# A change to a kernel

A Trainium2 kernel in raw Bass. Each change is traced through the code before it is run; then its result is given, and at the end why.

## The inputs

The reference program's inputs, by name, type and shape:

~~~text
x: float32 [2, 1024, 2048]
ctx_4096: float32 [2, 2048, 2048]
g_xattn: float32 [1]
g_ffn: float32 [1]
L0_xattn_x1_scale: float32 [1]
L0_xattn_x1_zp: float32 [1]
L0_xattn_x2_scale: float32 [1]
L0_xattn_x2_zp: float32 [1]
L0_ffn_U: float32 [2048, 512]
L0_ffn_S: float32 [512]
L0_ffn_V: float32 [2048, 512]
~~~

## The kernel

This version passes the check below. Parts that the changes do not touch are left out, as marked.

~~~python
import concourse.bass as bass
from concourse import mybir
from contextlib import ExitStack
def gated_block_program(nc, x, ctx_in, params, U_t, S, V, out):
    f32, bf16, f16 = mybir.dt.float32, mybir.dt.bfloat16, mybir.dt.float16
    i32, u8 = mybir.dt.int32, mybir.dt.uint8
    ALU, ACT, AX = mybir.AluOpType, mybir.ActivationFunctionType, mybir.AxisListType
    P = 128
    NB, SEQ, D = x.shape
    RANK = V.shape[1]
    KT = D // P
    RT = RANK // P
    W = 512
    HW = 1024
    NQ = D // W
    TB = SEQ // P
    NT = NB * TB
    CK = 2
    CQ = KT // CK
    CB = NQ * CQ
    R = 4
    G = 3
    NST = 10
    CG = 4
    GW = P // CG
    H_PE = (5, 6, 7)
    X_PE = TB - 1
    NU8 = 8
    EPS = 1e-5
    MAGIC = 1.5 * 2.0 ** 23
    XS = 2.0 ** 9
    WS = 2.0 ** 14
    HS = 2.0 ** -15
    x_rows = x.rearrange("b s d -> (b s) d")
    out_rows = out.rearrange("b s d -> (b s) d")
    ctx_k = ctx_in.rearrange("b (k p) n -> b p k n", p=P)
    V_k = V.rearrange("(k p) r -> p k r", p=P)
    U_r = U_t.rearrange("(r p) o -> p r o", p=P)
    es = ExitStack()
    with es:
        def sb(name, shape, dt):
            return es.enter_context(nc.sbuf_tensor(name, shape, dt))
        def sem(name):
            return es.enter_context(nc.semaphore(name))
        q2 = sb("q2", [P, NQ, KT, W], bf16)
        v_hl = sb("v_hl", [P, KT, 2, W], f16)
        u_hl = sb("u_hl", [P, NQ, RT, 2, W], f16)
        ring = sb("ring", [P, R, D], f32)
        corr = sb("corr", [P, D], f32)
        qn = sb("qn", [P, D], bf16)
        qT = sb("qT", [P, 2, KT, P], bf16)
        xn = sb("xn", [P, HW], f32)
        xs = sb("xs", [P, 2, 2, HW], f16)
        xT = sb("xT", [P, 2, 2, KT // 2, P], f16)
        hbuf = sb("hbuf", [P, 2, 2 * RT, P], f16)
        stage = sb("stage", [P, 2, CK, W], f32)
        u8r = sb("u8r", [P, NU8, CK * W], u8)
        ident_b = sb("ident_b", [P, P], bf16)
        ones_f = sb("ones_f", [P, P], f32)
        ones_b = sb("ones_b", [P, P], bf16)
        par = sb("par", [P, 6 + RT], f32)
        const = sb("const", [P, 24], f32)
        st1 = sb("st1", [P, NQ, 6], f32)
        st2 = sb("st2", [P, R, NQ, 6], f32)
        ln1 = sb("ln1", [P, 2, 10], f32)
        ln2 = sb("ln2", [P, 2, 10], f32)
        r1p = sb("r1p", [P, R, NQ], f32)
        bvec = sb("bvec", [P, R, 2], f32)
        ssq = sb("ssq", [P, 8 + 2 * NQ], f32)
        wsc = sb("wsc", [P, 4, 1 + NQ], f32)
        us_scale = sb("us_scale", [P, NQ, RT], f32)
        cy = sb("cy", [P, NQ], f32)
        bank = [es.enter_context(nc.psum_tensor(f"bank{i}", [P, W], f32)) for i in range(8)]
        hs, hT = hbuf[:, 0, :, :], hbuf[:, 1, :, :]
        x_u8 = qn[:, HW:D].bitcast(u8)
        s_all = corr[:, 3 * W:3 * W + RANK]
        v_raw = u_hl[:, :, :, :, :].rearrange("p n r a w -> p (n r) (a w)").bitcast(f32)
        junk = hT.rearrange("p k w -> p (k w)").bitcast(bf16)
        flat2 = lambda a: a.rearrange("p a w -> p (a w)")
        v_room = v_hl[:, :, :, :].rearrange("p k a w -> p k (a w)").bitcast(f32)
        q2_room = q2[:, :, :, :].rearrange("p n k w -> p n (k w)").bitcast(f32)\
            .rearrange("p n (s a w) -> p n s a w", s=4, a=CK)
        stages = [v_room[:, CK * i:CK * i + CK, :] for i in range(8)] + [stage[:, i, :, :] for i in range(2)]
        xT_q = lambda g: xT[:, g, :, :, :].rearrange("p a k w -> p (a k) w").bitcast(bf16)
        q_in = {0: qT[:, 1, :, :], 1: xT_q(0), 2: xT_q(1)}
        qT_of = lambda t: q_in[t] if t < G else qT[:, (t + 1) % 2, :, :]
        hT_of = lambda u: hT if u < NT - 1 else qT[:, 1, 0:2 * RT, :].bitcast(f16)
        u_homes = [(qn[:, :].bitcast(f32), flat2(qT[:, 1, :, :]).bitcast(f32)),
                   (flat2(v_raw[:, 3 * NQ:3 * NQ + 2, :]), flat2(v_raw[:, 3 * NQ + 2:KT, :])),
                   (flat2(stage[:, 0, :, :]), flat2(stage[:, 1, :, :])),
                   (flat2(u8r[:, 0:4, :]).bitcast(f32), flat2(u8r[:, 4:8, :]).bitcast(f32))]
        u_half = lambda n, i: u_homes[n][i]
        u_raw = lambda n, r: u_homes[n][r // 2][:, r % 2 * W:(r % 2 + 1) * W]
        (C_R1, C_R2, C_C1, C_C2, C_NC1, C_NC2, _, C_F2, C_TG1, C_TG2, C_AF1, C_AF2, C_A, C_AFF,
         C_SMAX, C_SMIN, C_TV, C_EPS, C_WARM) = [const[:, i:i + 1] for i in range(19)]
        C_R, C_C, C_NC, C_F, C_TG, C_AF = [const[:, i:i + 2] for i in range(0, 12, 2)]
        P_S1, P_S2, P_Z1, P_Z2 = [par[:, i:i + 1] for i in range(4)]
        P_S, P_Z, P_G, s_col = par[:, 0:2], par[:, 2:4], par[:, 4:6], par[:, 6:6 + RT]
        par_in = sem("par_in")
        x_in = [[sem(f"x_in{i}_{n}") for n in range(NQ)] for i in range(R)]
# ... lines 101 to 113 left out
        ident_free = sem("ident_free")
        y_stored = [[sem(f"y_stored{i}_{n}") for n in range(NQ)] for i in range(R)]
        setup_ready = sem("setup_ready")
        ident_ready = sem("ident_ready")
        tanh_ready = sem("tanh_ready")
        small = sem("small")
        ratio_ready = sem("ratio_ready")
        centre_ready = sem("centre_ready")
        const_ready = sem("const_ready")
        smax_ready = sem("smax_ready")
        ctx_u8 = sem("ctx_u8")
        ctx_u8_dve = sem("ctx_u8_dve")
        ctx_u8_pool = sem("ctx_u8_pool")
        q2_pool = sem("q2_pool")
        q2_dve = sem("q2_dve")
        colsum_done = sem("colsum_done")
        parts_ready = sem("parts_ready")
        colsum_summed = sem("colsum_summed")
        corr_ready = sem("corr_ready")
        st_done = sem("st_done")
        var1_ready = sem("var1_ready")
        root1_ready = sem("root1_ready")
        var2_ready = sem("var2_ready")
        root2_ready = sem("root2_ready")
        ln2_ready = sem("ln2_ready")
        q_u8 = sem("q_u8")
        qn_ready = sem("qn_ready")
        row_ready = sem("row_ready")
        t_written = sem("t_written")
        t_read = sem("t_read")
        x1_row = sem("x1_row")
        x1_pre = sem("x1_pre")
# ... lines 146 to 154 left out
        h_lo = sem("h_lo")
        y_done = sem("y_done")
        y_ready = sem("y_ready")
        sq_done = sem("sq_done")
        norm_sum = sem("norm_sum")
# ... lines 160 to 163 left out
        split_lo = sem("split_lo")
        xt = lambda t: ring[:, t % R, :]
        xq = lambda t, n: ring[:, t % R, n * W:(n + 1) * W]
        MIXED = [(6, 0), (6, 1), (7, 0), (6, 2), (6, 3), (7, 1), (7, 2), (7, 3)]
        unit = lambda t, n: G * n + t if t < G else 6 * NQ + MIXED.index((t, n)) if t in (6, 7) else NQ * t + n
        part_count = lambda t, h=1: 2 * t + h + 1 if t < G else 2 * G + t - G + 1
        WHOLE = (27, 31)
        POOL_WHOLE = (1, 2, 3, 4, 5)
        on_dve = lambda c: c in WHOLE or CQ <= c < CB and c % 2 == 1
        act_u8 = lambda c: c + 1 - sum(i <= c for i in WHOLE + POOL_WHOLE)
        dve_count = lambda c: sum(on_dve(i) for i in range(c + 1))
        pool_count = lambda c: c + 1 - dve_count(c)
        unit_bank = lambda t, n: bank[4 * (n % 2) + t] if t < G else bank[(unit(t, n) - NQ * G) % 3]
        colsum_bank = lambda b, n: bank[4 * (n % 2) + 3] if b == 0 else bank[n]
        h_bank = lambda u: bank[3 + u % 2]
        x_dma = lambda u: u + 1 - (u > X_PE)
        x_bank = lambda g, half: bank[(2 * g + half) % 3]
        h_dma = lambda u: u + 1 - sum(v <= u for v in H_PE)
        ident_h = ident_b[:, :].bitcast(f16)
        y_bank = lambda i: bank[5 + i % 3]
        chunk = lambda c: (c // CB, c % CB // CQ, c % CQ)
        q2_chunk = lambda c: flat2(q2[:, c % CB // CQ, CK * (c % CQ):CK * (c % CQ) + CK, :])
        KORD = [[12, 13, 14, 15, 8, 9, 10, 11], [0, 1, 2, 3, 4, 5, 6, 7]]
        VORD = [k // 2 for g in KORD for k in g[::2]]
        VP = KT // 2
        GROUPS = ((0, 1), (1, NQ + 1))
        xhalf = lambda t, g: ring[:, t % R, (1 - g) * HW:(2 - g) * HW]
        S1_END = lambda t: unit(t, NQ - 1) + 1
        stage0, stage1 = stages[8:10]
        room = [q2_room[:, 3, i, :, :] for i in range(4)]
        SPOT, used = {}, {}
        for c in range(CB):
            SPOT[c] = (stages[c % NST], stage_in[c % NST], c - NST)
        pair = lambda a: a.rearrange("p (a w) -> p a w", a=CK)
        PLACES = {"stage0": (stage0, stage_in[8]), "stage1": (stage1, stage_in[9]),
                  "xn": (pair(xn[:, :]), spare_in["xn"]), "qn": (pair(qn[:, :].bitcast(f32)), spare_in["qn"]),
                  "corr0": (pair(corr[:, 0:HW]), spare_in["corr0"]), "corr1": (pair(corr[:, HW:D]), spare_in["corr1"])}
        for i in range(4):
            PLACES[f"room{i}"] = (room[i], room_in[i])
        ORDER = ["stage0", "stage1"] * 5 + ["xn", "qn", "corr0", "corr1", "stage0", "stage1", "qn", "corr0", "corr1",
# ... lines 204 to 208 left out
        XN_CHUNK = CB + ORDER.index("xn")
        QN_CHUNK, CORR_CHUNK = used["qn"], max(used["corr0"], used["corr1"])
        LANDED = {c: 16 * sum(SPOT[i][1] is SPOT[c][1] for i in range(c + 1)) for c in range(2 * CB)}
        NEXT = {SPOT[c][2]: c for c in range(CB, 2 * CB) if SPOT[c][2] is not None}
        block = es.enter_context(nc.Block())
        @block.gpsimd
        def _(pool):
            def op2(c):
                b, n, i = chunk(c)
                if c in POOL_WHOLE:
                    pool.wait_ge(SPOT[c][1], LANDED[c])
                    nc.gpsimd.tensor_scalar(u8r[:, c % NU8, :], flat2(SPOT[c][0]), C_R2, P_Z2, ALU.mult, ALU.add)\
                        .then_inc(ctx_u8_pool, 1)
                    pool.wait_ge(ctx_u8_pool, POOL_WHOLE.index(c) + 1)
                else:
                    pool.wait_ge(ctx_u8, act_u8(c))
                if c == 0:
                    pool.wait_ge(centre_ready, 1)
                if b > 0:
                    pool.wait_ge(s1_done, unit(TB * b - 1, n) + 1)
                nc.gpsimd.tensor_scalar(q2_chunk(c), u8r[:, c % NU8, :], C_NC2, 1.0, ALU.add, ALU.mult)\
                    .then_inc(q2_pool, 1)
            def pre_row(t):
                pool.wait_ge(q_u8, part_count(t))
                pool.wait_ge(row_ready, t + 1)
                nc.gpsimd.tensor_scalar(xt(t), xt(t), bvec[:, t % R, 1:2], 1.0, ALU.add, ALU.mult).then_inc(x1_row, 1)
            def pre(t, n):
                pool.wait_ge(x1_row, t + 1)
                pool.wait_ge(corr_ready, NQ * (t // TB) + n + 1)
                nc.gpsimd.tensor_tensor(xq(t, n), xq(t, n), corr[:, n * W:(n + 1) * W], ALU.add).then_inc(x1_pre, 1)
            nc.gpsimd.memset(ident_b[:, :], 0.0).then_inc(setup_ready, 1)
            nc.gpsimd.memset(ones_f[:, :], 1.0).then_inc(setup_ready, 1)
            nc.gpsimd.memset(ones_b[:, :], 1.0).then_inc(setup_ready, 1)
            nc.gpsimd.memset(C_EPS, EPS).then_inc(setup_ready, 1)
            pool.wait_ge(setup_ready, 4)
            nc.gpsimd.affine_select(out=ident_b[:, :], in_=ident_b[:, :], compare_op=ALU.not_equal, fill=1.0,
                                    base=0, pattern=[[-1, P]], channel_multiplier=1).then_inc(ident_ready, 1)
            for c in range(CQ):
                if not on_dve(c):
                    op2(c)
            for n in range(NQ - 1):
                for i, c in enumerate(range(CQ * (n + 1), CQ * (n + 2), 2)):
                    op2(c)
                    if n == 0 and i < G:
                        pre_row(i)
                for t in range(G):
                    pre(t, n)
            for t in range(G):
                pre(t, NQ - 1)
            for t in range(G, NT):
                if t == TB:
                    for c in range(CB, 2 * CB):
                        op2(c)
                if t == G:
                    pool.wait_ge(t_written, 2 * G)
                    nc.gpsimd.memset(ident_h, 0.0).then_inc(ident_free, 1)
                    pool.wait_ge(ident_free, 1)
                    nc.gpsimd.affine_select(out=ident_h, in_=ident_h, compare_op=ALU.not_equal, fill=1.0, base=0,
                                            pattern=[[-1, P]], channel_multiplier=1).then_inc(ident_ready, 1)
                if t not in (6, 7):
# ... lines 269 to 277 left out
        def _(sp):
            def load_x(t, n):
                if t >= R:
                    sp.wait_ge(y_stored[t % R][n], 16 * (t // R))
                sp.dma_start(xq(t, n), x_rows[t * P:(t + 1) * P, n * W:(n + 1) * W]).then_inc(x_in[t % R][n], 16)
            def load_chunk(c):
                b, n, i = chunk(c)
                if c >= NST and c - NST in WHOLE:
                    sp.wait_ge(ctx_u8_dve, WHOLE.index(c - NST) + 1)
                elif c >= NST and c - NST in POOL_WHOLE:
                    sp.wait_ge(ctx_u8_pool, POOL_WHOLE.index(c - NST) + 1)
                elif c >= NST:
                    sp.wait_ge(ctx_u8, act_u8(c - NST))
                sp.dma_start(SPOT[c][0], ctx_k[b, :, CK * i:CK * i + CK, n * W:(n + 1) * W]).then_inc(SPOT[c][1], 16)
            def load_v(j):
                sp.dma_start(v_raw[:, 2 * j:2 * j + 2, :], V_k[:, 2 * j:2 * j + 2, :]).then_inc(v_in[j], 16)
            def q_transpose(t):
                sp.wait_ge(qn_ready, part_count(t))
                if t > G:
                    sp.wait_ge(s1_done, S1_END(t - 2 if t > G + 1 else 0))
                sp.dma_start_transpose(qT_of(t), qn[:, :]).then_inc(qT_in, 16)
            def x_transpose_half(u, g):
                sp.wait_ge(xs_hi, 2 * u + g + 1)
                sp.wait_ge(xs_lo, 2 * u + g + 1)
                if u >= 1:
                    sp.wait_ge(mm3_half, 2 * (u - 1) + g + 1)
                else:
                    sp.wait_ge(s1_done, S1_END(G - 1))
                sp.dma_start_transpose(xT[:, g, :, :, :].rearrange("p a k w -> p (a k) w"),
                                       flat2(xs[:, g, :, :])).then_inc(xT_in[g], 16)
            def x_transpose(u):
                x_transpose_half(u, 0)
                x_transpose_half(u, 1)
            def h_transpose(u):
                sp.wait_ge(h_hi, u + 1)
                sp.wait_ge(h_lo, u + 1)
                if u == 0:
                    sp.wait_ge(sq_done, 16)
                if u == NT - 1:
                    sp.wait_ge(s1_done, S1_END(NT - 2))
                elif u >= 1:
                    sp.wait_ge(y_done, NQ * u)
                sp.dma_start_transpose(hT_of(u), hs.rearrange("p k w -> p (k w)")).then_inc(hT_in, 16)
            def store(u, n):
                sp.wait_ge(y_ready, NQ * u + n + 1)
                sp.dma_start(out_rows[u * P:(u + 1) * P, n * W:(n + 1) * W], xq(u, n)).then_inc(y_stored[u % R][n], 16)
            def turn(u, h=True, x=None, x_last=None):
                store(u, 0)
                store(u, 1)
                if x is not None:
                    x_transpose(x)
                if u + R < NT:
                    load_x(u + R, 0)
                store(u, 2)
                if h:
                    h_transpose(u + 1)
                if u + R < NT:
                    load_x(u + R, 1)
                store(u, 3)
                if x_last is not None:
                    x_transpose(x_last)
                if u + R < NT:
                    load_x(u + R, 2)
                    load_x(u + R, 3)
# ... lines 342 to 415 left out
            for n in range(NQ):
                load_x(8, n)
            turn(5, False)
            q_transpose(8)
            turn(6, False)
            q_transpose(9)
            turn(7, False)
            q_transpose(10)
            x_transpose(8)
            x_transpose(9)
            h_transpose(8)
            for u in range(TB, NT - 2):
                if u + 3 < NT:
                    q_transpose(u + 3)
                x_transpose(u + 2)
                turn(u)
            h_transpose(NT - 1)
            turn(NT - 2, False)
            turn(NT - 1, False)
            for i in range(R):
                for n in range(NQ):
                    sp.wait_ge(y_stored[i][n], 16 * (NT // R))
        @block.tensor
        def _(pe):
            def q_pieces(t, h):
                if t == 2:
                    pe.wait_ge(t_read, h + 1)
                pe.wait_ge(qn_ready, part_count(t, h))
                dst = bank[4 + 2 * (t % 2) + h][:, :].bitcast(bf16)
                for k in range(8):
                    mm = nc.tensor.transpose(dst[:, k * P:(k + 1) * P], qn[:, (8 * h + k) * P:(8 * h + k + 1) * P],
                                             ident_b[:, :])
                mm.then_inc(t_written, 1)
            def need_chunk(c):
                if on_dve(c):
                    pe.wait_ge(q2_dve, dve_count(c))
                else:
                    pe.wait_ge(q2_pool, pool_count(c))
            def colsum(b, n, k0=0, k1=KT):
                if k0 == 0 and b == 0 and n >= 2:
                    pe.wait_ge(corr_ready, n - 1)
                if k0 == 0 and b > 0:
                    if n < NQ - 1:
                        pe.wait_ge(x1_ready, S1_END(TB - 1))
                    else:
                        pe.wait_ge(h_hi, TB - 1)
                        pe.wait_ge(h_lo, TB - 1)
                for k in range(k0, k1):
                    if k % CK == 0:
                        need_chunk(CB * b + CQ * n + k // CK)
                    if b == 0:
                        mm = nc.tensor.matmul(colsum_bank(b, n)[:, :], ones_b[:, :], q2[:, n, k, :],
                                              start=(k == 0), stop=(k == KT - 1))
                    else:
                        g = k % CG * GW
                        mm = nc.tensor.matmul(colsum_bank(b, n)[g:g + GW, :], ones_b[:, g:g + GW], q2[:, n, k, :],
                                              start=(k < CG), stop=(k >= KT - CG), tile_position=(0, g))
                if k1 == KT:
                    mm.then_inc(colsum_done, 1)
            def colsum_total(n):
                pe.wait_ge(parts_ready, n + 1)
                nc.tensor.matmul(colsum_bank(1, n)[:, :], ones_f[:, :], corr[:, n * W:(n + 1) * W],
                                 start=True, stop=True).then_inc(colsum_summed, 1)
            def s1_part(t, n, k0=0, k1=KT):
                i = unit(t, n)
                if k0 == 0:
                    if t < G:
                        if n == 0:
                            pe.wait_ge(t_read, 2 * t + 1)
                        if n >= 2:
                            pe.wait_ge(x1_ready, unit(t, n - 2) + 1)
                    else:
                        if n == 0:
                            pe.wait_ge(qT_in, 16 * (t - G + 1))
                        if i < NQ * G + 3:
                            pe.wait_ge(x1_ready, unit(i - NQ * G, 2) + 1)
                        else:
                            pe.wait_ge(x1_ready, i - 2)
                        if t == TB and n == 0:
                            pe.wait_ge(corr_ready, 2 * NQ - 1)
                for k in range(k0, k1):
                    if t < G and n == 0 and k == KT // 2:
                        pe.wait_ge(t_read, 2 * t + 2)
                    mm = nc.tensor.matmul(unit_bank(t, n)[:, :], qT_of(t)[:, k, :], q2[:, n, k, :],
                                          start=(k == 0), stop=(k == KT - 1))
                if k1 == KT:
                    mm.then_inc(s1_done, 1)
            def s1(t):
                for n in range(NQ):
                    s1_part(t, n)
            def mm3(u):
# ... lines 507 to 518 left out
                for g in range(2):
# ... lines 520 to 529 left out
                    for a, k in enumerate(KORD[g]):
                        if u == 0 and a % 2 == 0:
                            pe.wait_ge(split_lo, VORD.index(k // 2) + 1)
                        mm = nc.tensor.matmul(h_bank(u)[:, :], xT[:, g, 0, k % 8, :], v_hl[:, k, 1, :],
                                              start=False, stop=(g == 1 and a == 7))
                    mm.then_inc(mm3_half, 1)
            def x_pieces(g):
                pe.wait_ge(xs_hi, 2 * X_PE + g + 1)
                pe.wait_ge(xs_lo, 2 * X_PE + g + 1)
                for half in range(2):
                    if 2 * g + half < 3:
                        pe.wait_ge(x1_ready, S1_END(TB - 1) - (2, 1, 0)[2 * g + half])
                    else:
                        pe.wait_ge(xT_copied, 1)
                    dst = x_bank(g, half)[:, :].bitcast(f16)
                    for k in range(8):
                        mm = nc.tensor.transpose(dst[:, k * P:(k + 1) * P], xs[:, g, half, k * P:(k + 1) * P], ident_h)
                    mm.then_inc(xT_written, 1)
            def h_pieces(u):
                if u == H_PE[0]:
                    pe.wait_ge(ident_ready, 2)
                pe.wait_ge(h_hi, u + 1)
                pe.wait_ge(h_lo, u + 1)
                dst = h_bank(u)[:, :].bitcast(f16)
                for k in range(2 * RT):
                    mm = nc.tensor.transpose(dst[:, k * P:(k + 1) * P], hs[:, k, :], ident_h)
                mm.then_inc(hT_written, 1)
            def mm4(u):
                if u in H_PE:
# ... lines 559 to 561 left out
                for n in range(NQ):
                    i = NQ * u + n
                    if i < 2:
                        pe.wait_ge(x1_ready, unit(1 + i, NQ - 1) + 1)
                    elif i == 2:
                        pe.wait_ge(corr_ready, NQ)
                        pe.wait_ge(norm_ready, 2)
                    else:
                        pe.wait_ge(y_ready, i - 2)
                    if u == 0:
                        pe.wait_ge(split_hi, VP + RT * (n + 1))
                    if u == TB - 1 and n == 2:
                        for j in range(NQ - 1):
                            colsum_total(j)
                    t_hi, t_lo = hT_of(u)[:, 0:RT, :], hT_of(u)[:, RT:2 * RT, :]
                    for r in range(RT):
                        nc.tensor.matmul(y_bank(i)[:, :], t_hi[:, r, :], u_hl[:, n, r, 0, :], start=(r == 0), stop=False)
                        nc.tensor.matmul(y_bank(i)[:, :], t_lo[:, r, :], u_hl[:, n, r, 0, :], start=False, stop=False)
                    for r in range(RT):
                        if u == 0:
                            pe.wait_ge(split_lo, VP + RT * n + r + 1)
                        mm = nc.tensor.matmul(y_bank(i)[:, :], t_hi[:, r, :], u_hl[:, n, r, 1, :],
                                              start=False, stop=(r == RT - 1))
                    mm.then_inc(y_done, 1)
            def norm_sums(g):
                c0, c1 = 8 * g, 8 * g + 8
                pe.wait_ge(sq_done, c1)
                if g == 0:
                    pe.wait_ge(corr_ready, NQ - 1)
                    dst = bank[3][:, c0:c1]
                else:
                    pe.wait_ge(corr_ready, NQ)
                    dst = bank[7][:, c0:c1]
                nc.tensor.matmul(dst, ones_f[:, :], ssq[:, c0:c1], start=True, stop=True).then_inc(norm_sum, 1)
            pe.wait_ge(setup_ready, 4)
            pe.wait_ge(ident_ready, 1)
            colsum(0, 0, 0, CK)
# ... lines 599 to 672 left out
        def _(act):
            def op1(c):
                act.wait_ge(SPOT[c][1], LANDED[c])
                if c >= NU8 and c < CB or c >= CB + NU8:
                    if on_dve(c - NU8):
                        act.wait_ge(q2_dve, dve_count(c - NU8))
                    else:
                        act.wait_ge(q2_pool, pool_count(c - NU8))
                nc.scalar.activation(u8r[:, c % NU8, :], flat2(SPOT[c][0]), ACT.Identity,
                                     bias=P_Z2, scale=C_R2).then_inc(ctx_u8, 1)
            def refill(c):
                b, n, i = chunk(c)
                if SPOT[c][2] is not None:
                    act.wait_ge(ctx_u8, act_u8(SPOT[c][2]))
                act.dma_start(SPOT[c][0], ctx_k[b, :, CK * i:CK * i + CK, n * W:(n + 1) * W]).then_inc(SPOT[c][1], 16)
            def stream(a, b):
                for i in range(a, b):
                    op1(CB + i)
                    if CB + i in NEXT:
                        refill(NEXT[CB + i])
            def op2(t):
                if t < G:
                    for h in range(2):
                        act.wait_ge(q_u8, part_count(t, h))
                        if h == 1:
                            act.wait_ge(qn_ready, part_count(t, 0))
                        nc.scalar.activation(qn[:, h * HW:(h + 1) * HW], x_u8[:, h * HW:(h + 1) * HW], ACT.Identity,
                                             bias=C_NC1, accum_out=r1p[:, t % R, h:h + 1]).then_inc(qn_ready, 1)
                else:
                    act.wait_ge(q_u8, part_count(t))
                    if t >= R:
                        act.wait_ge(row_ready, t - R + 1)
                    nc.scalar.activation(qn[:, :], x_u8, ACT.Identity, bias=C_NC1,
                                         accum_out=r1p[:, t % R, 0:1]).then_inc(qn_ready, 1)
            def qT_half(t, h):
                act.wait_ge(t_written, 2 * t + h + 1)
                nc.scalar.activation(qT_of(t)[:, 8 * h:8 * h + 8, :].rearrange("p k w -> p (k w)"),
                                     bank[4 + 2 * (t % 2) + h][:, :].bitcast(bf16), ACT.Copy).then_inc(t_read, 1)
            def root1(t):
                act.wait_ge(var1_ready, t + 1)
                nc.scalar.activation(ln1[:, t % 2, 3:4], ln1[:, t % 2, 1:2], ACT.Sqrt, bias=C_EPS).then_inc(root1_ready, 1)
            def root2(u):
                act.wait_ge(var2_ready, u + 1)
                nc.scalar.activation(ln2[:, u % 2, 3:4], ln2[:, u % 2, 1:2], ACT.Sqrt, bias=C_EPS).then_inc(root2_ready, 1)
            def weight_root(g):
                w0, w1 = GROUPS[g]
                act.wait_ge(norm_total, g + 1)
                nc.scalar.activation(wsc[:, 1, w0:w1], wsc[:, 0, w0:w1], ACT.Sqrt).then_inc(norm_root, 1)
            def x_hi_half(u, g):
                scale, bias = ln2[:, u % 2, 8:9], ln2[:, u % 2, 9:10]
                act.wait_ge(ln2_ready, u + 1)
                if u - 1 == X_PE:
                    act.wait_ge(xT_written, 2 * g + 2)
                elif u > 0:
                    act.wait_ge(xT_in[g], 16 * x_dma(u - 1))
                nc.scalar.activation(xs[:, g, 0, :], xhalf(u, g), ACT.Identity, bias=bias, scale=scale).then_inc(xs_hi, 1)
            def x_hi(u):
                x_hi_half(u, 0)
                x_hi_half(u, 1)
            def hid_hi(u):
                act.wait_ge(mm3_half, 2 * u + 2)
                if u - 1 in H_PE:
                    act.wait_ge(hT_written, H_PE.index(u - 1) + 1)
                elif u > 0:
                    act.wait_ge(hT_in, 16 * h_dma(u - 1))
                else:
                    act.wait_ge(s1_done, S1_END(G - 1))
                nc.scalar.activation(hs[:, 0:RT, :].rearrange("p k w -> p (k w)"), h_bank(u)[:, :], ACT.Copy, scale=HS)\
                    .then_inc(h_hi, 1)
            def hT_copy(u):
                act.wait_ge(hT_written, H_PE.index(u) + 1)
                act.wait_ge(y_done, NQ * u)
                nc.scalar.activation(hT[:, :, :].rearrange("p k w -> p (k w)"), h_bank(u)[:, :].bitcast(f16), ACT.Copy)\
                    .then_inc(hT_copied, 1)
            def column_parts(n):
                act.wait_ge(colsum_done, NQ + n + 1)
                act.wait_ge(x1_pre, unit(TB - 1, n) + 1)
                if n == 0:
                    act.wait_ge(ctx_u8, act_u8(CORR_CHUNK))
                nc.scalar.activation(corr[:, n * W:(n + 1) * W], colsum_bank(1, n)[:, :], ACT.Copy,
                                     scale=1.0 / GW).then_inc(parts_ready, 1)
            def column_correction(b, n):
                if b > 0:
                    act.wait_ge(colsum_summed, n + 1)
                else:
                    act.wait_ge(colsum_done, n + 1)
                    if n == 0:
                        act.wait_ge(const_ready, 1)
                    elif n == NQ - 1:
                        act.wait_ge(smax_ready, 1)
                nc.scalar.activation(corr[:, n * W:(n + 1) * W], colsum_bank(b, n)[:, :], ACT.Identity,
                                     bias=C_AFF, scale=C_AF1).then_inc(corr_ready, 1)
            squares = [0]
            def square(i, src):
                if squares[0]:
                    act.wait_ge(sq_done, squares[0])
                squares[0] += 1
                nc.scalar.activation(junk, src, ACT.Square, accum_out=ssq[:, i:i + 1]).then_inc(sq_done, 1)
            def v_square(j):
                act.wait_ge(v_in[j], 16)
                square(j, v_raw[:, 2 * j:2 * j + 2, :].rearrange("p k w -> p (k w)"))
            def u_squares(n):
                act.wait_ge(u_in[n], 32)
                for i in range(2):
                    square(8 + 2 * n + i, u_half(n, i))
            def v_high(i):
                act.wait_ge(norm_ready, 1)
                k = slice(2 * VORD[i], 2 * VORD[i] + 2)
                if i == 0:
                    act.wait_ge(ctx_u8, act_u8(CB - 1))
                    act.wait_ge(ctx_u8_dve, len(WHOLE))
                    act.wait_ge(ctx_u8_pool, len(POOL_WHOLE))
                nc.scalar.activation(v_hl[:, k, 0, :], v_raw[:, k, :], ACT.Copy, scale=wsc[:, 3, 0:1])\
                    .then_inc(split_hi, 1)
            def u_high(n):
                act.wait_ge(norm_ready, 2)
                act.wait_ge(split_lo, VP + RT * (0, 0, 0, 2)[n])
                for r in range(RT):
                    nc.scalar.activation(u_hl[:, n, r, 0, :], u_raw(n, r), ACT.Copy, scale=us_scale[:, n, r:r + 1])\
                        .then_inc(split_hi, 1)
            for n in (0, 1):
                act.dma_start(xq(0, n), x_rows[0:P, n * W:(n + 1) * W]).then_inc(x_in[0][n], 16)
            act.wait_ge(par_in, 16)
            nc.scalar.activation(C_TG, P_G, ACT.Tanh).then_inc(tanh_ready, 1)
            act.wait_ge(setup_ready, 4)
            nc.scalar.activation(C_WARM, C_EPS, ACT.Sqrt)
            root1(0)
# ... lines 800 to 865 left out
            op2(4)
            act.wait_ge(split_lo, VP + RT * NQ)
            refill(CB)
            refill(CB + 1)
# ... lines 870 to 941 left out
        def _(dve):
            ts, stt, tt = nc.vector.tensor_scalar, nc.vector.scalar_tensor_tensor, nc.vector.tensor_tensor
            smalls = [0]
            def step(ins):
                smalls[0] += 1
                ins.then_inc(small, 1)
                dve.wait_ge(small, smalls[0])
            def early(ins):
                smalls[0] += 1
                ins.then_inc(small, 1)
            def ratios():
                dve.wait_ge(par_in, 16)
                nc.vector.reciprocal(C_R, P_S).then_inc(ratio_ready, 1)
                dve.wait_ge(ratio_ready, 1)
                step(ts(C_C, P_Z, 0.0, 255.0, ALU.max, ALU.min))
                step(ts(C_C, C_C, MAGIC, None, ALU.add))
                step(ts(C_C, C_C, MAGIC, None, ALU.subtract))
                ts(C_NC, C_C, -1.0, None, ALU.mult).then_inc(centre_ready, 1)
                dve.wait_ge(centre_ready, 1)
            def constants():
                step(tt(C_F, P_Z, C_C, ALU.subtract))
                dve.wait_ge(tanh_ready, 1)
                step(ts(C_A, C_TG1, P_S1, P_S2, ALU.mult, ALU.mult))
                step(ts(C_AF, C_F, C_A, -1.0, ALU.mult, ALU.mult))
                ts(C_AFF, C_AF1, -float(D), C_F2, ALU.mult, ALU.mult).then_inc(const_ready, 1)
                dve.wait_ge(const_ready, 1)
            def largest_s():
                dve.wait_ge(s_in, 16)
                step(nc.vector.tensor_reduce(C_SMAX, s_all, AX.X, ALU.max))
                step(nc.vector.tensor_reduce(C_SMIN, s_all, AX.X, ALU.min))
                ts(C_SMAX, C_SMIN, -1.0, C_SMAX, ALU.mult, ALU.max).then_inc(smax_ready, 1)
                dve.wait_ge(smax_ready, 1)
            def sums1(t):
                for n in range(NQ):
                    dve.wait_ge(x_in[t % R][n], 16 * (t // R + 1))
                    ins = nc.vector.bn_stats(st1[:, n, :], xq(t, n))
                ins.then_inc(st_done, 1)
            def variance1(t):
                mean, var, neg, _, half_var = [ln1[:, t % 2, i:i + 1] for i in range(5)]
                dve.wait_ge(st_done, t + 1)
                nc.vector.bn_aggr(ln1[:, t % 2, 0:2], st1[:, :, :]).then_inc(var1_ready, 1)
                dve.wait_ge(var1_ready, t + 1)
                early(ts(neg, mean, -1.0, None, ALU.mult))
                early(ts(half_var, var, EPS, -0.5, ALU.add, ALU.mult))
            def quantise(t):
                neg, root, half_var, y, ratio, a, scale, bias = [ln1[:, t % 2, i:i + 1] for i in range(2, 10)]
                dve.wait_ge(root1_ready, t + 1)
                step(nc.vector.reciprocal(y, root))
                early(ts(ratio, y, C_R1, None, ALU.mult))
                step(ts(a, half_var, y, y, ALU.mult, ALU.mult))
                step(ts(scale, a, 1.5, ratio, ALU.add, ALU.mult))
                step(ts(bias, neg, scale, P_Z1, ALU.mult, ALU.add))
                if 0 < t <= G:
                    dve.wait_ge(t_written, 2 * t)
                elif t > G:
                    dve.wait_ge(qT_in, 16 * (t - G))
                if t == R:
                    dve.wait_ge(split_lo, VP + RT)
                if t == TB:
                    dve.wait_ge(ctx_u8, act_u8(QN_CHUNK))
                if t < G:
                    for h in range(2):
                        ts(x_u8[:, h * HW:(h + 1) * HW], ring[:, t % R, h * HW:(h + 1) * HW], scale, bias,
                           ALU.mult, ALU.add).then_inc(q_u8, 1)
                else:
                    ts(x_u8, xt(t), scale, bias, ALU.mult, ALU.add).then_inc(q_u8, 1)
            def row_correction(t):
                dve.wait_ge(qn_ready, part_count(t))
                if t >= R:
                    dve.wait_ge(x1_row, t - R + 1)
                if t < G:
                    ins = ts(bvec[:, t % R, 1:2], r1p[:, t % R, 0:1], r1p[:, t % R, 1:2], C_AF2, ALU.add, ALU.mult)
                else:
                    ins = ts(bvec[:, t % R, 1:2], r1p[:, t % R, 0:1], C_AF2, None, ALU.mult)
                ins.then_inc(row_ready, 1)
            def op2(c):
                if c in WHOLE:
                    dve.wait_ge(SPOT[c][1], LANDED[c])
                    if c >= NU8:
                        dve.wait_ge(q2_dve, dve_count(c - NU8))
                    ts(u8r[:, c % NU8, :], flat2(SPOT[c][0]), C_R2, P_Z2, ALU.mult, ALU.add).then_inc(ctx_u8_dve, 1)
                    dve.wait_ge(ctx_u8_dve, WHOLE.index(c) + 1)
                else:
                    dve.wait_ge(ctx_u8, act_u8(c))
                ts(q2_chunk(c), u8r[:, c % NU8, :], C_NC2, None, ALU.add).then_inc(q2_dve, 1)
            def x1_unit(t, n):
                i = unit(t, n)
                dve.wait_ge(x1_pre, i + 1)
                dve.wait_ge(s1_done, i + 1)
                stt(xq(t, n), unit_bank(t, n)[:, :], C_A, xq(t, n), ALU.mult, ALU.add).then_inc(x1_ready, 1)
                dve.wait_ge(x1_ready, i + 1)
                nc.vector.bn_stats(st2[:, t % R, n, :], xq(t, n)).then_inc(st2_ready, 1)
            def x1_units(t, ns):
                for n in ns:
                    x1_unit(t, n)
            def variance2(u):
                mean, var, neg, _, half_var = [ln2[:, u % 2, i:i + 1] for i in range(5)]
                dve.wait_ge(st2_ready, S1_END(u))
                if u >= 2:
                    dve.wait_ge(xs_hi, 2 * (u - 1))
                nc.vector.bn_aggr(ln2[:, u % 2, 0:2], st2[:, u % R, :, :]).then_inc(var2_ready, 1)
                dve.wait_ge(var2_ready, u + 1)
                early(ts(neg, mean, -1.0, None, ALU.mult))
                early(ts(half_var, var, EPS, -0.5, ALU.add, ALU.mult))
            def scale2(u):
                neg, root, half_var, y, scaled, a, scale, bias = [ln2[:, u % 2, i:i + 1] for i in range(2, 10)]
                dve.wait_ge(root2_ready, u + 1)
                step(nc.vector.reciprocal(y, root))
                early(ts(scaled, y, XS, None, ALU.mult))
                step(ts(a, half_var, y, y, ALU.mult, ALU.mult))
                step(ts(scale, a, 1.5, scaled, ALU.add, ALU.mult))
                ts(bias, neg, scale, None, ALU.mult).then_inc(ln2_ready, 1)
            def stats2(u):
                variance2(u)
                scale2(u)
            def x_lo_half(u, g):
                mean, scale = ln2[:, u % 2, 0:1], ln2[:, u % 2, 8:9]
                if 2 * u + g > 0:
                    dve.wait_ge(xs_lo, 2 * u + g)
                if u == 6 and g == 0:
                    dve.wait_ge(ctx_u8, act_u8(XN_CHUNK))
                ts(xn[:, :], xhalf(u, g), mean, scale, ALU.subtract, ALU.mult).then_inc(xn_ready, 1)
                dve.wait_ge(xn_ready, 2 * u + g + 1)
                dve.wait_ge(xs_hi, 2 * u + g + 1)
                tt(xs[:, g, 1, :], xn[:, :], xs[:, g, 0, :], ALU.subtract).then_inc(xs_lo, 1)
            def x_lo(u):
                x_lo_half(u, 0)
                x_lo_half(u, 1)
            def xT_copy(g):
                for half in range(2):
                    dve.wait_ge(xT_written, 2 * g + half + 1)
                    dve.wait_ge(mm3_half, 2 * (X_PE - 1) + g + 1)
                    nc.vector.tensor_copy(xT[:, g, half, :, :].rearrange("p k w -> p (k w)"),
                                          x_bank(g, half)[:, :].bitcast(f16)).then_inc(xT_copied, 1)
            def hid_lo(u):
                dve.wait_ge(h_hi, u + 1)
                flat = lambda a: a.rearrange("p k w -> p (k w)")
                stt(flat(hs[:, RT:2 * RT, :]), h_bank(u)[:, :], HS, flat(hs[:, 0:RT, :]), ALU.mult, ALU.subtract)\
                    .then_inc(h_lo, 1)
            def y_unit(u, n):
                i = NQ * u + n
                dve.wait_ge(y_done, i + 1)
                stt(xq(u, n), y_bank(i)[:, :], cy[:, n:n + 1], xq(u, n), ALU.mult, ALU.add).then_inc(y_ready, 1)
            def y_units(u):
                for n in range(NQ):
                    y_unit(u, n)
            def norm_sum_up(g):
                w0, w1 = GROUPS[g]
                dve.wait_ge(norm_sum, g + 1)
                if g == 0:
                    sums = bank[3][:, 0:8]
                else:
                    sums = bank[7][:, 8:16].rearrange("p (n a) -> p n a", a=2)
                nc.vector.tensor_reduce(wsc[:, 0, w0:w1], sums, AX.X, ALU.add).then_inc(norm_total, 1)
            def norm(g):
                w0, w1 = GROUPS[g]
                root, power, scale = [wsc[:, i, w0:w1] for i in range(1, 4)]
                dve.wait_ge(norm_root, g + 1)
                step(ts(root, root, C_SMAX if g else 1.0, 1e-30, ALU.mult, ALU.max))
                step(ts(power.bitcast(i32), root.bitcast(i32), 0x7F800000, None, ALU.bitwise_and))
                step(nc.vector.reciprocal(scale, power))
                step(ts(scale, scale, WS, None, ALU.mult))
                if g == 0:
                    step(ts(C_TV, power, 1.0 / (XS * HS * WS * WS), None, ALU.mult))
                    ts(C_TV, C_TV, C_TG2, None, ALU.mult).then_inc(norm_ready, 1)
                else:
                    step(ts(cy[:, :], power, C_TV, None, ALU.mult))
                    for n in range(NQ):
                        ins = ts(us_scale[:, n, :], s_col, wsc[:, 3, 1 + n:2 + n], None, ALU.mult)
                    ins.then_inc(norm_ready, 1)
                dve.wait_ge(norm_ready, g + 1)
            def v_low(i):
                k = slice(2 * VORD[i], 2 * VORD[i] + 2)
                dve.wait_ge(split_hi, i + 1)
                stt(v_hl[:, k, 1, :], v_raw[:, k, :], wsc[:, 3, 0:1], v_hl[:, k, 0, :], ALU.mult, ALU.subtract)\
                    .then_inc(split_lo, 1)
            def u_low(n):
                for r in range(RT):
                    dve.wait_ge(split_hi, VP + RT * n + r + 1)
                    stt(u_hl[:, n, r, 1, :], u_raw(n, r), us_scale[:, n, r:r + 1], u_hl[:, n, r, 0, :],
                        ALU.mult, ALU.subtract).then_inc(split_lo, 1)
            ratios()
            sums1(0)
# ... lines 1125 to 1249 left out
            y_unit(5, 0)
            y_unit(5, 1)
            sums1(8)
            variance1(8)
            y_unit(5, 2)
            y_unit(5, 3)
            quantise(8)
            hid_lo(7)
            row_correction(8)
            y_unit(6, 0)
            y_unit(6, 1)
            sums1(9)
            variance1(9)
            y_unit(6, 2)
            y_unit(6, 3)
            quantise(9)
            y_unit(7, 0)
            y_unit(7, 1)
            row_correction(9)
            sums1(10)
            y_unit(7, 2)
            y_unit(7, 3)
            variance1(10)
            quantise(10)
            x1_unit(8, 0)
            row_correction(10)
            x1_units(8, (1, 2, 3))
            stats2(8)
            x_lo(8)
            x1_units(9, range(NQ))
            stats2(9)
            x_lo(9)
            hid_lo(8)
            x1_units(10, (0, 1))
            sums1(11)
            x1_unit(10, 2)
            for u in range(TB, NT):
                if u + 2 < NT:
                    x1_unit(u + 2, 3)
                    stats2(u + 2)
                    if u + 3 < NT:
                        variance1(u + 3)
                        quantise(u + 3)
                    x_lo(u + 2)
                    if u + 3 < NT:
                        row_correction(u + 3)
                if u + 1 < NT:
                    hid_lo(u + 1)
                y_units(u)
                if u + 3 < NT:
                    x1_units(u + 3, (0, 1))
                    if u + 4 < NT:
                        sums1(u + 4)
                    x1_unit(u + 3, 2)
_SCALARS = ['L0_xattn_x1_scale', 'L0_xattn_x2_scale', 'L0_xattn_x1_zp', 'L0_xattn_x2_zp', 'g_xattn', 'g_ffn']
_OUTS = [((2, 1024, 2048), 'float32')]
def kernel(**inputs):
# ... lines 1307 to 1312 left out
    S = _np.asarray(inputs['L0_ffn_S'])
# ... lines 1314 to 1316 left out
    for name, a in (('x', inputs['x']), ('ctx_4096', inputs['ctx_4096']), ('params', params),
# ... lines 1318 to 1320 left out
        args.append(nc.dram_tensor(f"in_{name}_dram", a.shape, _mybir.dt.from_np(a.dtype), kind="ExternalInput").ap())
    for i, (shape, dtype) in enumerate(_OUTS):
        dt = _mybir.dt.from_np(_np.dtype(dtype))
        args.append(nc.dram_tensor(f"out_{i}_dram", shape, dt, kind="ExternalOutput").ap())
# ... lines 1325 to 1328 left out
~~~

## The check

Each version is built for the chip and then run in the instruction-level simulator with its race detector on. The run must end, and the outputs must be finite and agree with the reference within bounds. A version can fail by a data race, a semaphore race, a deadlock, NaN or inf, wrong values, a read of memory that it has not written, or a refusal by the build. The simulator fills memory that was never written with NaN and refuses most reads of bytes that still belong to an earlier tile.

## Change 1, to the kernel above

~~~diff
--- before.py
+++ after.py
@@ -58,6 +58,7 @@
         ident_b = sb("ident_b", [P, P], bf16)
         ones_f = sb("ones_f", [P, P], f32)
         ones_b = sb("ones_b", [P, P], bf16)
+        ones_h = sb("ones_h", [P, P], f16)
         par = sb("par", [P, 6 + RT], f32)
         const = sb("const", [P, 24], f32)
         st1 = sb("st1", [P, NQ, 6], f32)
@@ -127,7 +128,8 @@
         q2_pool = sem("q2_pool")
         q2_dve = sem("q2_dve")
         colsum_done = sem("colsum_done")
-        parts_ready = sem("parts_ready")
+        parts_hi = sem("parts_hi")
+        parts_lo = sem("parts_lo")
         colsum_summed = sem("colsum_summed")
         corr_ready = sem("corr_ready")
         st_done = sem("st_done")
@@ -181,6 +183,8 @@
         h_dma = lambda u: u + 1 - sum(v <= u for v in H_PE)
         ident_h = ident_b[:, :].bitcast(f16)
         y_bank = lambda i: bank[5 + i % 3]
+        part_hi = lambda n: corr[:, n * W:n * W + W // 2].bitcast(f16)
+        part_lo = lambda n: corr[:, n * W + W // 2:(n + 1) * W].bitcast(f16)
         chunk = lambda c: (c // CB, c % CB // CQ, c % CQ)
         q2_chunk = lambda c: flat2(q2[:, c % CB // CQ, CK * (c % CQ):CK * (c % CQ) + CK, :])
         KORD = [[12, 13, 14, 15, 8, 9, 10, 11], [0, 1, 2, 3, 4, 5, 6, 7]]
@@ -243,6 +247,7 @@
             pool.wait_ge(setup_ready, 4)
             nc.gpsimd.affine_select(out=ident_b[:, :], in_=ident_b[:, :], compare_op=ALU.not_equal, fill=1.0,
                                     base=0, pattern=[[-1, P]], channel_multiplier=1).then_inc(ident_ready, 1)
+            nc.gpsimd.memset(ones_h[:, :], 4.0 / GW).then_inc(setup_ready, 1)
             for c in range(CQ):
                 if not on_dve(c):
                     op2(c)
@@ -319,6 +324,13 @@
                     sp.wait_ge(y_done, NQ * u)
                 sp.dma_start_transpose(hT_of(u), hs.rearrange("p k w -> p (k w)")).then_inc(hT_in, 16)
             def store(u, n):
+                if NQ * u + n == NQ * NT - 1:
+                    for h in range(2):
+                        o = n * W + h * W // 2
+                        sp.wait_ge(y_ready, NQ * NT + h)
+                        sp.dma_start(out_rows[u * P:(u + 1) * P, o:o + W // 2], ring[:, u % R, o:o + W // 2])\
+                            .then_inc(y_stored[u % R][n], 16)
+                    return
                 sp.wait_ge(y_ready, NQ * u + n + 1)
                 sp.dma_start(out_rows[u * P:(u + 1) * P, n * W:(n + 1) * W], xq(u, n)).then_inc(y_stored[u % R][n], 16)
             def turn(u, h=True, x=None, x_last=None):
@@ -434,7 +446,7 @@
             turn(NT - 1, False)
             for i in range(R):
                 for n in range(NQ):
-                    sp.wait_ge(y_stored[i][n], 16 * (NT // R))
+                    sp.wait_ge(y_stored[i][n], 16 * (NT // R + (i == R - 1 and n == NQ - 1)))
         @block.tensor
         def _(pe):
             def q_pieces(t, h):
@@ -473,9 +485,12 @@
                 if k1 == KT:
                     mm.then_inc(colsum_done, 1)
             def colsum_total(n):
-                pe.wait_ge(parts_ready, n + 1)
-                nc.tensor.matmul(colsum_bank(1, n)[:, :], ones_f[:, :], corr[:, n * W:(n + 1) * W],
-                                 start=True, stop=True).then_inc(colsum_summed, 1)
+                pe.wait_ge(setup_ready, 5)
+                pe.wait_ge(parts_hi, n + 1)
+                pe.wait_ge(parts_lo, n + 1)
+                nc.tensor.matmul(colsum_bank(1, n)[:, :], ones_h[:, :], part_hi(n), start=True, stop=False)
+                nc.tensor.matmul(colsum_bank(1, n)[:, :], ones_h[:, :], part_lo(n), start=False, stop=True)\
+                    .then_inc(colsum_summed, 1)
             def s1_part(t, n, k0=0, k1=KT):
                 i = unit(t, n)
                 if k0 == 0:
@@ -574,6 +589,16 @@
                         for j in range(NQ - 1):
                             colsum_total(j)
                     t_hi, t_lo = hT_of(u)[:, 0:RT, :], hT_of(u)[:, RT:2 * RT, :]
+                    if i == NQ * NT - 1:
+                        for o in (0, W // 2):
+                            dst, w = y_bank(i)[:, o:o + W // 2], u_hl[:, n, :, :, o:o + W // 2]
+                            for r in range(RT):
+                                nc.tensor.matmul(dst, t_hi[:, r, :], w[:, r, 0, :], start=(r == 0), stop=False)
+                                nc.tensor.matmul(dst, t_lo[:, r, :], w[:, r, 0, :], start=False, stop=False)
+                            for r in range(RT):
+                                mm = nc.tensor.matmul(dst, t_hi[:, r, :], w[:, r, 1, :], start=False, stop=(r == RT - 1))
+                            mm.then_inc(y_done, 1)
+                        continue
                     for r in range(RT):
                         nc.tensor.matmul(y_bank(i)[:, :], t_hi[:, r, :], u_hl[:, n, r, 0, :], start=(r == 0), stop=False)
                         nc.tensor.matmul(y_bank(i)[:, :], t_lo[:, r, :], u_hl[:, n, r, 0, :], start=False, stop=False)
@@ -749,8 +774,7 @@
                 act.wait_ge(x1_pre, unit(TB - 1, n) + 1)
                 if n == 0:
                     act.wait_ge(ctx_u8, act_u8(CORR_CHUNK))
-                nc.scalar.activation(corr[:, n * W:(n + 1) * W], colsum_bank(1, n)[:, :], ACT.Copy,
-                                     scale=1.0 / GW).then_inc(parts_ready, 1)
+                nc.scalar.activation(part_hi(n), colsum_bank(1, n)[:, :], ACT.Copy, scale=0.25).then_inc(parts_hi, 1)
             def column_correction(b, n):
                 if b > 0:
                     act.wait_ge(colsum_summed, n + 1)
@@ -1078,8 +1102,18 @@
                 flat = lambda a: a.rearrange("p k w -> p (k w)")
                 stt(flat(hs[:, RT:2 * RT, :]), h_bank(u)[:, :], HS, flat(hs[:, 0:RT, :]), ALU.mult, ALU.subtract)\
                     .then_inc(h_lo, 1)
+            def column_low(n):
+                dve.wait_ge(parts_hi, n + 1)
+                stt(part_lo(n), colsum_bank(1, n)[:, :], 0.25, part_hi(n), ALU.mult, ALU.subtract).then_inc(parts_lo, 1)
             def y_unit(u, n):
                 i = NQ * u + n
+                if i == NQ * NT - 1:
+                    for h in range(2):
+                        o = h * W // 2
+                        dve.wait_ge(y_done, i + 1 + h)
+                        stt(xq(u, n)[:, o:o + W // 2], y_bank(i)[:, o:o + W // 2], cy[:, n:n + 1],
+                            xq(u, n)[:, o:o + W // 2], ALU.mult, ALU.add).then_inc(y_ready, 1)
+                    return
                 dve.wait_ge(y_done, i + 1)
                 stt(xq(u, n), y_bank(i)[:, :], cy[:, n:n + 1], xq(u, n), ALU.mult, ALU.add).then_inc(y_ready, 1)
             def y_units(u):
@@ -1262,6 +1296,9 @@
             variance1(9)
             y_unit(6, 2)
             y_unit(6, 3)
+            column_low(0)
+            column_low(1)
+            column_low(2)
             quantise(9)
             y_unit(7, 0)
             y_unit(7, 1)
@@ -1269,6 +1306,7 @@
             sums1(10)
             y_unit(7, 2)
             y_unit(7, 3)
+            column_low(3)
             variance1(10)
             quantise(10)
             x1_unit(8, 0)
~~~

### Trace

1. Hunks in order.
 - `ones_h`: new f16 SBUF tile, 256 bytes per partition. `parts_ready` becomes `parts_hi` and `parts_lo`, one semaphore more.
 - `part_hi(n)`, `part_lo(n)`: f16 views of the two halves of `corr` slice n.
 - Pool: a memset of `ones_h`, fifth increment of `setup_ready`.
 - SP: the last store is split in two; the final wait on `y_stored[3][3]` changes.
 - PE: `colsum_total` becomes two f16 matmuls. `mm4` for the last unit runs in two column halves, with two `y_done` increments.
 - ACT: `column_parts` writes `part_hi`, scale 0.25.
 - DVE: new `column_low(n)`; the last `y_unit` is split in two; calls `column_low(0..2)` come before `quantise(9)` and `column_low(3)` after `y_unit(7, 3)`.

2. Space. With D = 2048, RANK = 512, KT = 16, RT = 4: q2 65536, v_hl, u_hl and ring 32768 each, giving 163840. Adding corr 8192, qn 4096, qT 8192, xn 4096, xs 8192, xT 8192, hbuf 4096, stage 8192, u8r 8192 gives 225280. ident_b 256, ones_f 512, ones_b 256 give 226304. The small tiles total 1096, giving 227400. With `ones_h` it is 227656, against 229376 bytes active per partition. The old layout already exceeds 208 KiB, so the full 16 KiB DMA scratch cannot have been carved out here. The bytes left absorb small-tile padding. The new tile fits.

3. Does the fifth `setup_ready` increment disturb waits for 4? Pool itself executes `pool.wait_ge(setup_ready, 4)` before the new memset, so increment five cannot stand in for one of the first four. `pe.wait_ge(setup_ready, 5)` precedes the first read of `ones_h` in `colsum_total`. The producer is therefore complete before that read.

4. Numeric content of the column totals. Each group of 32 output rows holds the sum over 4 k values of 128 partitions: 512 terms. The largest magnitude is 512 * 255 = 130560, and times 0.25 it is 32640, below the f16 limit 65504. `ones_h` is 4/32 = 0.125, exact in f16. The 32 equal rows per group contribute 32 * 0.25 * 0.125 = 1 times the group sum, as before with 1/32 and 1.0. The high part plus the residual keeps about 22 bits. The values stay right.

5. Byte ranges. For n = 0, `part_hi` is f32 columns 0:256 of `corr`, that is 512 f16 elements, and `part_lo` is columns 256:512. For n = 3 they are 1536:1792 and 1792:2048. Shapes are [128, 512] each, matching the bank output. `stt` has one PSUM input and one SBUF input, all starting at partition 0, with f16 output to SBUF: legal. The matmul operands are both f16 in SBUF.

6. Does DVE write `part_lo` before the old readers of `corr` are finished? ACT waits `x1_pre` for `unit(TB - 1, n) + 1` and, at n = 0, `ctx_u8` for CORR_CHUNK, before it writes `part_hi(n)` and increments `parts_hi`. DVE waits `dve.wait_ge(parts_hi, n + 1)`, so the ordering is inherited. ACT and DVE both read bank n, but the DVE read waits for the ACT one to end. PE overwrites bank n in `colsum_total` only after both `parts_hi` and `parts_lo` reach n + 1. ACT then overwrites `corr` after `colsum_summed` n + 1, which follows both matmuls. This chain is closed by its waits.

7. Could `column_low` make a cycle? PE needs `parts_lo` 3 in `mm4(7)` at n = 2, i.e. unit 30. DVE issues `column_low(0..2)` after `y_unit(6, 3)` and before `y_unit(7, 0)`, so it does not sit behind unit 30. It needs `colsum(1, 0..2)`, whose printed start wait is `x1_ready` at `S1_END(7)`; those x1 units are earlier in DVE order. `column_low(3)` follows `y_unit(7, 3)`; its total is not in the loop `for j in range(NQ - 1)`. The PE and ACT call sites of the colsum, `column_parts` and the fourth total are left out, so no more can be settled. Nothing printed forms a cycle.

8. Final store counts. NT = 16, so NQ * NT = 64 and the last unit is i = 63, (15, 3). DVE increments `y_ready` to 64 after the first half and 65 after the second; SP waits 64 and 65. The earlier `y_stored[3][3]` stores are t = 3, 7, 11, giving 48; two final DMAs give 80. The last wait is 16 * (4 + 1) = 80, the full sum, so sharing the semaphore is harmless. The ring columns stored first are 1536:1792, while DVE writes 1792:2048: disjoint.

9. `y_done` counts: the first half raises it to 64, the second to 65. DVE waits `i + 1 + h`, 64 then 65. No mismatch.

10. The PSUM bank of the last unit: `y_bank(63)` is bank[5 + 0] = bank 5. Its previous user is i = 60; PE waits `y_ready` 61 before the first half. The sequence on PE is then: for o = 0, 12 matmuls into bank5 columns 0:256, `mm.then_inc(y_done, 1)` making 64; immediately for o = 256, 12 matmuls into columns 256:512 of the same bank5, with no wait between. Does the second `start=True` damage the first half? By the Trainium skill's PSUM page it clears written bits over the whole bank and leaves data; the first group is already complete. Values survive.

11. Is a DVE read of bank 5 concurrent with those writes? DVE at h = 0 waits only `y_done` 64 and reads `y_bank(i)[:, 0:256]`. At that time PE proceeds into the second twelve matmuls, 256 columns each, all 128 partitions. Disjoint columns do not help: the Trainium skill's PSUM page states that TensorE writing and VectorE reading the same bank and quadrant at the same time raise a collision even at disjoint columns, and that ordering must be by bank and quadrant. PE's next wait on DVE would have to lie between the halves, and none does. The DVE read has no wait on `y_done` 65 either. The accesses are unordered, and the work on each side is long enough to overlap: twelve matmuls of 256 columns against one 256-element vector instruction.

12. The split of SP and ring does not alter that. Ranking: the column total path closes by `parts_hi`, `parts_lo` and `colsum_summed`. The only fault found is bank 5 at unit 63, met on every schedule since no wait orders DVE's read against PE's second half. The forecast is a PSUM bank conflict between PE and DVE; the remaining doubt is whether the detector compares banks or only bytes.

Verdict before the run: it fails with a data race (chance of passing: 23 in 100).

### Result

The version failed with a data race.

~~~text
PsumBankConflict: PSUM bank conflict (core 0): DVE READ(bank5) and the earlier PE WRITE(bank5) both use PSUM bank 5, partitions 0-31, and nothing orders them: the earlier instruction is PE instruction #2814 and engine DVE is only synchronized with PE instructions through #2802.
Prior Instruction I-4189 :  PE Matmult out=[dt.float32@bank5_set+256:[[512, 128], [1, 256]]] in=[dt.float16@u_hl_set+16128:[[16384, 128], [1, 256]], dt.float16@qT_set+2432:[[4096, 128], [1, 128]]] start_tensor_calc=False stop_tensor_calc=True tile_size=(128, 128) tile_position=(0, 0)  update:S[y_done]++1
Current Instruction I-6304 : DVE TensorScalarPtr wait:S[y_done]>=64 out=[dt.float32@ring_set+7680:[[8192, 128], [1, 256]]] in=[dt.float32@bank5_set:[[512, 128], [1, 256]], dt.float32@cy_set+3:[[4, 128], [1, 1]], dt.float32@ring_set+7680:[[8192, 128], [1, 256]]] op0=AluOpType.mult reverse0=False op1=AluOpType.add reverse1=False apply_transpose=False is_tensor_scalar_addr=False is_scalar_tensor_tensor=True is_tensor_tensor_scan=False negate_second_output=False  update:S[y_ready]++1
~~~

## Trying a fix

Step 11 found it: PE #2814 is the second half's last matmul, while `wait:S[y_done]>=64` synchronises DVE only through #2802, twelve instructions earlier. The halves need separate banks; bank 6 serves, its last reader being unit 61, which `y_ready` 62 covers.

~~~diff
--- before.py
+++ after.py
@@ -591,6 +591,8 @@
                     t_hi, t_lo = hT_of(u)[:, 0:RT, :], hT_of(u)[:, RT:2 * RT, :]
                     if i == NQ * NT - 1:
-                        for o in (0, W // 2):
-                            dst, w = y_bank(i)[:, o:o + W // 2], u_hl[:, n, :, :, o:o + W // 2]
+                        for h in range(2):
+                            o = h * W // 2
+                            pe.wait_ge(y_ready, i - 2 + h)
+                            dst, w = y_bank(i + h)[:, o:o + W // 2], u_hl[:, n, :, :, o:o + W // 2]
                             for r in range(RT):
                                 nc.tensor.matmul(dst, t_hi[:, r, :], w[:, r, 0, :], start=(r == 0), stop=False)
@@ -1112,5 +1114,5 @@
                         o = h * W // 2
                         dve.wait_ge(y_done, i + 1 + h)
-                        stt(xq(u, n)[:, o:o + W // 2], y_bank(i)[:, o:o + W // 2], cy[:, n:n + 1],
+                        stt(xq(u, n)[:, o:o + W // 2], y_bank(i + h)[:, o:o + W // 2], cy[:, n:n + 1],
                             xq(u, n)[:, o:o + W // 2], ALU.mult, ALU.add).then_inc(y_ready, 1)
                     return
~~~

The first half stays in bank 5 and the second goes to bank 6, so DVE's read at `y_done` 64 meets no PE write. The new wait for `y_ready` 62 needs only unit 61, whose matmuls are already issued, so no cycle forms. Unit 62 reads bank 7. No count or space changes. What remains is a fault shown only at the end, such as wrong column totals; the trace's arithmetic speaks against it. Chance of passing: 93 in 100.

The patched version passed the check.

The run confirms that the two-bank patch passes the whole check; the patched version was not run on a chip. It cures the fault, since both reader and writer move to bank 6 for the second half. At `h` = 0 the added wait repeats the existing `pe.wait_ge(y_ready, i - 2)`; at `h` = 1 it keeps PE's write of bank 6 behind DVE's read of unit 61. Separate banks are one cure and not the only one: by the code, a PE wait for `y_ready` 64 before a second half in bank 5 would also order the two accesses (not run). The column-total hunks were not tested alone.

## Why change 1 failed

The deciding rule, from the skill's PSUM page and the message, is that ordering goes by bank and quadrant, not by columns. In the kernel before the change, one `y_done` increment followed all twelve matmuls of the unit.

A chip would be harmed too if the accesses overlap (not run): the page reports `PSUM_COLLISION`, with the colliding reader mostly getting wrong data.

The trace in hindsight. The forecast was right. Steps 10 and 11 decided it, and both hold. A recount gives the same 227656 bytes of 229376, 32640 as the scaled maximum, 80 for the final store wait, and 61 as the earlier `y_ready` wait. Step 12's doubt is settled: the detector compares banks, since it objects to disjoint columns. Step 7 left the PE and ACT call sites of the column totals open; the patched version keeps those changes and passes.

To carry over. When one PSUM unit is split into halves with a completion increment after each, check that the consumer released by the first half does not read or write the bank in a quadrant that TensorE is still writing, even at other columns. If the second half moves to another bank, check the wait against that bank's previous user.
